# A change to a kernel

A Trainium2 kernel in raw Bass. Each change is traced through the code before it is run; then its result is given, and at the end why.

## The inputs

From the reference program:

~~~python
kernel_name = 'mk_seq_postln_d2_jaxref_r4_71c541'
~~~

The reference program's inputs, by name, type and shape:

~~~text
L0_attn_x: float32 [2, 2048, 256]
L0_attn_Wq: float32 [256, 256]
L0_attn_Wk: float32 [256, 256]
L0_attn_Wv: float32 [256, 256]
L0_attn_Wo: float32 [256, 256]
L0_ffn_weight: float32 [256, 256]
L0_ffn_bias: float32 [256]
L0_ffn_delta_w: float32 [256, 8]
L0_ffn_delta_act: float32 [1]
L1_attn_Wq_down: float32 [256, 1024]
L1_attn_Wk_down: float32 [256, 1024]
L1_attn_Wv_down: float32 [256, 1024]
L1_attn_Wq_up_c: float32 [64, 8]
L1_attn_Wq_up_e: float32 [64, 8]
L1_attn_Wk_up_c: float32 [64, 8]
L1_attn_Wk_up_e: float32 [64, 8]
L1_attn_Wv_up: float32 [64, 16]
L1_attn_Wc: float32 [256, 256]
L1_ffn_wqkv: float32 [2, 256, 1536]
L1_ffn_q_scale: float32 [2, 64]
L1_ffn_k_scale: float32 [2, 64]
L1_ffn_wo: float32 [2, 512, 256]
L1_ffn_ln_g: float32 [2, 256]
L1_ffn_ln_b: float32 [2, 256]
L1_ffn_w1: float32 [2, 256, 1364]
L1_ffn_b1: float32 [2, 1364]
L1_ffn_w2: float32 [2, 682, 256]
L1_ffn_b2: float32 [2, 256]
~~~

## The kernel

This version passes the check below. Parts that the changes do not touch are left out, as marked.

~~~python
from contextlib import ExitStack
import numpy as np
import concourse.bass as bass
from concourse import mybir
F32 = mybir.dt.float32
BF16 = mybir.dt.bfloat16
I32 = mybir.dt.int32
ALU = mybir.AluOpType
ACT = mybir.ActivationFunctionType
AX = mybir.AxisListType
B, T, C = 2, 2048, 256
P = 128
NT = T // P
KT = C // P
CH = 512
NCH = T // CH
TPC = CH // P
NEG = -1e30
EPS = 1e-5
H, D = 16, 16
GH = 4
NG = H // GH
VW = D + 1
PARTS = 3
Q_PART = [0, 0, 1, 0, 1, 2]
K_PART = [0, 1, 0, 2, 1, 0]
NS = len(Q_PART)
KS = NS * D
LAT = 64
BLK = 32
NB = C // BLK
TINY = 1e-30
EXPONENT = 0x7F800000
FP4_MAX = 6.0
ROUND = 1.5 * 2.0 ** 23 * 0.5
DEPTH, LH, LD = 2, 8, 64
INNER = LH * LD
NP = LH // 2
HID = 682
NHT = -(-HID // P)
HLAST = HID - (NHT - 1) * P
ITEMS = [(g, c) for g in range(NG) for c in (range(NCH) if g % 2 == 0 else reversed(range(NCH)))]
STEPS = [(n, g, c, kt) for n, (g, c) in enumerate(ITEMS) for kt in range(TPC * (c + 1))]
DIAGONAL = [s for s, (n, g, c, kt) in enumerate(STEPS) if kt >= TPC * c]
# ... lines 45 to 51 stand in the diff
        own = []
        for j in range(GH):
            own += [(n, (j, 1, i, cc)) for i in range(TPC) for cc in range(c)]
            own += [(n, (j, heads, i, c)) for i, heads in enumerate((4, 2, 1, 1)) if j % heads == 0]
        slots += own[:TURN_LAG] + ([(n - 1, "maxima")] if n else []) + own[TURN_LAG:]
    slots.append((len(ITEMS) - 1, "maxima"))
    fixed = 128
    cost = [fixed + (CH if what == "maxima" or what[3] < ITEMS[n][1] else what[1] * (what[2] + 1) * P)
            for n, what in slots]
    work = [GH * (fixed + CH - max(0, kt - TPC * c) * P) for n, g, c, kt in STEPS]
    slots_to, work_to = np.cumsum(cost), np.concatenate([[0], np.cumsum(work)])
    due = {}
    for n in range(len(ITEMS)):
        first = next(s for s, step in enumerate(STEPS) if step[0] == n)
        due[max(0, first - ROWS_LAG)] = slots.index((n, "maxima")) + 1
    plan, taken = [], 0
    for s in range(len(STEPS) + 1):
        need = max([slots_to[m - 1] - RATE * (work_to[d] - work_to[s]) for d, m in due.items() if d >= s] + [0])
        upto = len(slots) if s == len(STEPS) else max(taken, int(np.searchsorted(slots_to, need)) + (need > 0))
        turn = [(ITEM_END[s - 3], "outputs")] if s - 3 in ITEM_END else []
        plan.append(turn + slots[taken:upto])
        taken = upto
# ... lines 74 to 79 stand in the diff
LOCAL_AHEAD = ["w_q", "w_k", "w_v", "w_o", "tables", "scales", "tab_ready"]
FFN_AHEAD = ["w2_in", "w1_in", "w_zero", "small_in", "h_in"]
class Stage:
    def __init__(self, nc, pool, names):
        self.nc = nc
        names = names.split()
        while len(pool) < len(names):
            pool.append(nc.alloc_semaphore(f"stage_sem{len(pool)}"))
        self.by_name = dict(zip(names, pool))
    def __getitem__(self, name):
        return self.by_name[name]
    def end(self, also=()):
        for s in [*self.by_name.values(), *also]:
            self.nc.sync.sem_clear(s)
        self.nc.all_engine_barrier()
def scratch(k, ctx, side=None):
    def sb(name, shape, dt=F32):
        k["names"].append(name)
        n = k["names"].count(name)
        return ctx.enter_context(k["nc"].sbuf_tensor(name if n == 1 else f"{name}_{n}", shape, dt, side=side))
    return sb
def program(nc, a, out):
    pool = []
    ps = nc.alloc_psum_tensor("banks", [P, 8, CH], F32)
    x = nc.alloc_sbuf_tensor("x_tok", [P, NT + 1, C], F32)
    identf = nc.alloc_sbuf_tensor("identf", [P, P], F32)
    identb = nc.alloc_sbuf_tensor("identb", [P, P], BF16)
    mask_qk = nc.alloc_sbuf_tensor("mask_qk", [P, P], BF16)
    mask_kq = nc.alloc_sbuf_tensor("mask_kq", [P, P], BF16)
    wqk1 = nc.alloc_sbuf_tensor("wqk1", [P, KT, NG, P], F32)
    wrot1 = nc.alloc_sbuf_tensor("wrot1", [P, KT, NG, P], F32)
    wv1 = nc.alloc_sbuf_tensor("wv1", [P, KT, C], F32)
    wq_lin = nc.alloc_sbuf_tensor("wq_lin", [P, KT, C], F32)
    act_factor = nc.alloc_sbuf_tensor("act_factor", [P, 1], F32)
    k = dict(nc=nc, a=a, out=out, pool=pool, ps=ps, x=x, identf=identf, identb=identb, mask_qk=mask_qk,
             mask_kq=mask_kq, wqk1=wqk1, wrot1=wrot1, wv1=wv1, wq_lin=wq_lin, act_factor=act_factor,
             names=[])
    k["ahead"] = {name: nc.alloc_semaphore(f"ahead_{name}") for name in LOCAL_AHEAD + FFN_AHEAD}
    prepare(k)
    with nc.Fori(0, B) as b, ExitStack() as late:
        for layer in range(2):
            causal_attention(k, b, layer, late)
            if layer == 0:
                linear(k)
        sb = scratch(k, late)
        x2, keep = sb("x_mid", [P, NT + 1, C]), sb("x_kept", [P, NT, C])
# ... lines 126 to 130 left out
def prepare(k):
    nc, a, ps, x = k["nc"], k["a"], k["ps"], k["x"]
    identf = k["identf"]
    S = Stage(nc, k["pool"], "consts wdown wup wlin zeroed masks wT wT_out fold built folded copied q chain wlT tan")
    NL = H * LAT // P
    with ExitStack() as ctx:
        sb = scratch(k, ctx)
# ... lines 138 to 149 left out
        with nc.Block() as block:
            @block.sync
            def _(sp):
# ... lines 153 to 155 left out
                for i, n in enumerate(("q", "k", "v")):
                    sp.dma_start(wd[:, i, :, :], a[f"L1_attn_W{n}_down"].rearrange("(t p) n -> p t n", p=P))\
                        .then_inc(S["wdown"], 16)
                for half in range(2):
                    rows = slice(half * LAT, half * LAT + LAT)
                    for i, n in enumerate(("q", "k")):
                        for e, m in enumerate("ce"):
# ... lines 163 to 176 left out
            def _(act):
                act.wait_ge(S["wlin"], 64)
                act.activation(small[0][:, :], dl[:, :], ACT.Tanh, scale=4.0).then_inc(S["tan"], 1)
                act.activation(da[:, :], da[:, :], ACT.Tanh, scale=4.0).then_inc(S["tan"], 1)
                act.wait_ge(S["tan"], 2)
                act.activation(dl[:, :], small[0][:, :], ACT.Exp, scale=0.5 * float(np.log(2.0))).then_inc(S["tan"], 1)
                act.activation(k["act_factor"][:, :], da[:, :], ACT.Exp, scale=0.5 * float(np.log(2.0)))\
# ... lines 184 to 188 left out
            def _(dve):
                dve.wait_ge(S["consts"], 48)
                dve.tensor_copy(k["identb"][:, :], identf[:, :]).then_inc(S["masks"], 1)
                dve.tensor_copy(k["mask_qk"][:, :], masks[:, 0, :]).then_inc(S["masks"], 1)
# ... lines 193 to 208 left out
                for i in range(len(KINDS) * KT):
                    src, kind, dst, qk = KINDS[i // KT]
                    dve.wait_ge(S["fold"], i + 1)
                    bank = ps[:, 4 + i % 2, 0:C]
                    if dst == "wv1":
                        dve.tensor_copy(k["wv1"][:, i % KT, :], bank).then_inc(S["copied"], 1)
                    else:
                        dve.tensor_copy(k[dst][:, i % KT, :, qk * 64:qk * 64 + 64],
                                        bank.rearrange("p (g n) -> p g n", g=NG)).then_inc(S["copied"], 1)
# ... lines 218 to 250 left out
def quantise(dve, done, src, n, big, small, factor, pointer, base=0):
    v = [q[:, :].rearrange("p (n e) -> p n e", e=BLK) for q in big]
    top, scale, inverse = (s[:, :] for s in small)
# ... lines 254 to 260 left out
    step(dve.tensor_reduce(top, src, AX.X, ALU.max, apply_absolute_value=True))
    step(dve.tensor_scalar(top, top, TINY, None, ALU.max))
    step(dve.tensor_scalar(scale.bitcast(I32), top.bitcast(I32), EXPONENT, None, ALU.bitwise_and))
    if pointer is None:
        step(dve.scalar_tensor_tensor(out=scale, in0=scale, scalar=0.25, in1=factor.rearrange("p n o -> p (n o)"),
                                      op0=ALU.mult, op1=ALU.mult))
    else:
        step(dve.tensor_scalar(scale, scale, pointer, 0.25, ALU.mult, ALU.mult))
    step(dve.reciprocal(inverse, scale))
# ... lines 270 to 273 left out
    step(dve.tensor_tensor(big[2][:, :], big[0][:, :], big[1][:, :], ALU.add))
    step(dve.tensor_tensor(big[2][:, :], big[2][:, :], big[1][:, :], ALU.subtract))
    step(dve.tensor_tensor(v[0], v[2], wide(scale), ALU.mult))
    assert count[0] == base + QUANT_STEPS
def causal_attention(k, b, layer, late):
    with ExitStack() as ctx:
        sb = scratch(k, ctx)
# ... lines 281 to 284 left out
        with ExitStack() as inner:
            sb = scratch(k, inner)
            parts, values = sb("parts", [P, NG, PARTS, T], BF16), sb("values", [P, NT, H, VW])
            stacks = sb("stack_q0", [P, NCH, GH, CH], BF16), sb("stack_k0", [P, NCH, GH, CH], BF16)
            project(k, b, layer, xT, parts, values, stacks)
            attend(k, parts, values, o, stacks, wo, k["a"]["L0_attn_Wo" if layer == 0 else "L1_attn_Wc"])
# ... lines 291 to 293 left out
def project(k, b, layer, xT, parts, values, stacks):
    nc, a, ps, x, identf = k["nc"], k["a"], k["ps"], k["x"], k["identf"]
    S = Stage(nc, k["pool"], "x_in w_in tables ones mm ev_act ev_dve v t high rest mid low stacked")
    rot = layer == 1
    NX, NV, NQ = 2 * NCH, NT // 2, NG * NCH
    per = 2 if rot else 1
    jobs = [("x", i) for i in range(NX)] + [("qk", i) for i in range(per * NCH)] + [("v", i) for i in range(NV)] \
        + [("qk", i) for i in range(per * NCH, per * NQ)]
    turns = [turn for u in range(NQ + 1) for turn in
             ((("take", u), ("split", u - 1)) if u != NCH else (("split", u - 1), ("values", 0), ("take", u)))
             if 0 <= turn[1] < NQ]
    place = {job: n for n, job in enumerate(jobs)}
    by_act = [n for n, (kind, i) in enumerate(jobs) if kind != "qk" and i % 2 == 0]
    def emptied(n):
        if n in by_act:
            return S["ev_act"], by_act.index(n) + 1
# ... lines 310 to 312 left out
    with ExitStack() as ctx:
        sb = scratch(k, ctx)
        if rot:
            wqk, wv = k["wqk1"], k["wv1"]
            tab = sb("rope", [P, 2, T])
            prod = sb("prod", [P, 2, 2, CH])
        else:
            wqk, wv = sb("wqk0", [P, KT, NG, P]), sb("wv0", [P, KT, C])
            qscale = sb("qscale", [P, 1])
        vbuf = sb("vbuf", [P, 2, CH])
        rbuf = sb("rbuf", [P, 2, CH])
        with nc.Block() as block:
            @block.sync
            def _(sp):
                if not rot:
                    for c in range(NCH):
# ... lines 329 to 331 left out
                    for t in range(KT):
                        for i, n in enumerate("qk"):
                            sp.dma_start(wqk[:, t, :, i * 64:i * 64 + 64],
                                         a[f"L0_attn_W{n}"][t * P:(t + 1) * P, :].rearrange("p (g n) -> p g n", g=NG))\
                                .then_inc(S["w_in"], 16)
                    sp.dma_start(wv[:, :, :], a["L0_attn_Wv"].rearrange("(t p) n -> p t n", p=P)).then_inc(S["w_in"], 16)
                else:
                    sp.dma_start(tab[:, :, :], a["c_rope"].rearrange("t p n -> p t n")).then_inc(S["tables"], 16)
                for part in ("high", "mid", "low"):
                    sp.wait_ge(S[part], NCH)
                for j in range(GH):
                    load_stack(sp, parts, stacks, 0, j, S["stacked"])
                sp.wait_ge(S["stacked"], 16 * 2 * NS * GH)
            @block.tensor
            def _(pe):
                for n in range(NX):
                    c, t = n // KT, n % KT
                    if not rot and n == 0:
                        pe.wait_ge(S["x_in"], 16 * NCH)
# ... lines 351 to 354 left out
                if not rot:
                    pe.wait_ge(S["w_in"], 16 * 5)
                for n in range(NX, len(jobs)):
                    kind, at = jobs[n]
                    pe.wait_ge(*emptied(n - 8))
                    if kind == "v":
                        for i in range(2):
                            tok = (2 * at + i) * P
# ... lines 363 to 365 left out
                    else:
                        u, r = at // per, at % per
                        g, c = u // NCH, u % NCH
# ... lines 369 to 372 left out
                        for t in range(KT):
                            ins = pe.matmul(ps[:, n % 8, :], w[:, t, g, :], xT[:, t, c * CH:(c + 1) * CH],
                                            start=(t == 0), stop=(t == KT - 1))
                    ins.then_inc(S["mm"], 1)
            def empty_bank(eng, copy, n):
                eng.wait_ge(S["mm"], n + 1)
                kind, v = jobs[n]
                if kind == "x":
                    dst, src = xT[:, n % KT, (n // KT) * CH:(n // KT + 1) * CH], ps[:, n % 8, :]
                else:
                    dst = values[:, 2 * v:2 * v + 2, :, 0:D]
# ... lines 384 to 386 left out
            def _(act):
# ... lines 388 to 392 left out
                for what, u in turns:
                    if what == "values":
                        empty("v")
                    if what == "take":
                        act.wait_ge(*v_ready(u))
                        act.copy(parts[:, u // NCH, 0, (u % NCH) * CH:(u % NCH + 1) * CH], vbuf[:, u % 2, :])\
                            .then_inc(S["high"], 1)
                    if what == "split":
                        m = u
                        act.wait_ge(S["rest"], m + 1)
                        act.copy(parts[:, m // NCH, 1, (m % NCH) * CH:(m % NCH + 1) * CH], rbuf[:, m % 2, :])\
                            .then_inc(S["mid"], 1)
            @block.vector
            def _(dve):
# ... lines 407 to 409 left out
                def empty(kind):
                    for n, job in enumerate(jobs):
# ... lines 412 to 415 left out
                for what, u in turns:
                    if what == "values":
                        empty("v")
                    if what == "take":
                        c = u % NCH
                        if rot:
                            for r in range(2):
# ... lines 423 to 426 left out
                                dve.tensor_tensor(prod[:, u % 2, r, :], ps[:, n % 8, :], tab[:, r, c * CH:(c + 1) * CH],
                                                  ALU.mult).then_inc(S["ev_dve"], 1)
                        else:
                            n = place["qk", u]
                            dve.wait_ge(S["mm"], n + 1)
                            if u >= 2:
                                dve.wait_ge(S["high"], u - 1)
                                dve.wait_ge(S["rest"], u - 1)
                            dve.tensor_scalar(vbuf[:, u % 2, :], ps[:, n % 8, :], qscale[:, 0:1], None, ALU.mult)\
                                .then_inc(S["ev_dve"], 1)
                    if what == "split":
                        m = u
                        dve.wait_ge(S["high"], m + 1)
                        dve.wait_ge(*v_ready(m))
                        if m >= 2:
                            dve.wait_ge(S["low"], m - 1)
                            dve.wait_ge(S["mid"], m - 1)
                        dve.tensor_tensor(rbuf[:, m % 2, :], vbuf[:, m % 2, :],
                                          parts[:, m // NCH, 0, (m % NCH) * CH:(m % NCH + 1) * CH],
                                          ALU.subtract).then_inc(S["rest"], 1)
            @block.gpsimd
            def _(pool):
                pool.memset(values[:, :, :, D:VW], 1.0).then_inc(S["ones"], 1)
                pool.wait_ge(S["ones"], 1)
                pool.memset(stacks[1][KS:KS + PARTS, :, :, :], 1.0).then_inc(S["ones"], 1)
                pool.wait_ge(S["ones"], 2)
                for what, u in turns:
                    if rot and what == "take":
                        pool.wait_ge(*emptied(place["qk", 2 * u + 1]))
                        if u >= 2:
                            pool.wait_ge(S["high"], u - 1)
                            pool.wait_ge(S["rest"], u - 1)
                        pool.tensor_tensor(vbuf[:, u % 2, :], prod[:, u % 2, 0, :], prod[:, u % 2, 1, :], ALU.add)\
                            .then_inc(S["v"], 1)
                    if what == "split":
                        m = u
                        pool.wait_ge(S["rest"], m + 1)
                        pool.wait_ge(S["mid"], m + 1)
                        cols = slice((m % NCH) * CH, (m % NCH + 1) * CH)
                        pool.tensor_tensor(parts[:, m // NCH, 2, cols], rbuf[:, m % 2, :], parts[:, m // NCH, 1, cols],
                                           ALU.subtract).then_inc(S["low"], 1)
    S.end()
def attend(k, parts, values, o, stacks, wo, wo_in):
    nc, ps = k["nc"], k["ps"]
# ... lines 471 to 484 stand in the diff
        mrow = sb("max_rows", [GH * TPC, 2, PARTS, P], BF16)
        rden = sb("rden", [P, TPC * GH])
        with nc.Block() as block:
            @block.sync
            def _(sp):
                sp.dma_start(wo[:, :, :], wo_in.rearrange("(t p) n -> p t n", p=P)).then_inc(S["w_in"], 16)
                for n, (g, c) in enumerate(ITEMS):
                    sp.wait_ge(S["max_split"], 4 * (n + 1))
                    for i in range(PARTS):
                        sp.dma_start(stacks[g % 2][0][KS + i:KS + i + 1, c, :, :], mrow[:, n % 2, i, :])\
                            .then_inc(S[f"rows{n}"], 16)
                    turn = n % NCH - (g > 0)
                    if g + 1 < NG and 0 <= turn < 2:
                        if g:
                            sp.wait_ge(S["bank_read"], SLOTS.index((NCH * g - 1, "outputs")) + 1)
                        for j in range(GH // 2):
                            load_stack(sp, parts, stacks[(g + 1) % 2], g + 1, turn * GH // 2 + j, S[f"stack{g + 1}"])
                sp.wait_ge(S["w_in"], 16)
            @block.gpsimd
            def _(pool):
                pool.memset(stacks[1][1][KS:KS + PARTS, :, :, :], 1.0).then_inc(S["ones_rows"], 1)
                pool.wait_ge(S["ones_rows"], 1)
                for i, s in enumerate(DIAGONAL):
                    off = (STEPS[s][3] - TPC * STEPS[s][2]) * P
                    pool.wait_ge(S["exped"], 2 * s + 4)
                    pool.wait_ge(S["causal"], i)
                    block = probs[:, s % 2, :, off:off + P]
                    pool.affine_select(block, block, [[0, GH], [1, P]], ALU.is_ge, 0.0, base=0, channel_multiplier=-1)\
                        .then_inc(S["causal"], 1)
            @block.tensor
            def _(pe):
                pe.sem_inc(S["pv_done"], 2)
                def first_pass(m):
                    n, what = SLOTS[m]
                    g, c = ITEMS[n]
                    if m >= NFP:
                        pe.wait_ge(S["bank_read"], m - NFP + 1)
                    bank = ps[:, FIRST_PASS + m % NFP, :]
                    if what == "outputs":
                        pe.wait_ge(S["o_out"], n + 1)
                        for i in range(TPC):
                            ins = pe.transpose(bank[:, i * P:(i + 1) * P], osb[:, i * P:(i + 1) * P],
                                               identf[:, :])
                        ins.then_inc(S["scored"], 1)
                        return
                    if what == "maxima":
                        pe.wait_ge(S["max_out"], n + 1)
                        pe.transpose(bank[0:GH * TPC, 0:P], neg_max[:, n % 2, :], identf[:, :]).then_inc(S["scored"], 1)
                        return
                    j0, heads, i, cc = what
                    sq, sk = stacks[g % 2]
                    if g and n % NCH == 0:
                        pe.wait_ge(S[f"stack{g}"], 16 * 2 * NS * GH)
                    diag = cc == c
                    width = (i + 1) * P if diag else CH
# ... lines 540 to 554 stand in the diff
                        pe.wait_ge(S["o_out"], n)
                    pe.wait_ge(S["exped"], 2 * s + 4)
                    if s in DIAGONAL:
# ... lines 558 to 564 stand in the diff
                for m in steps_slots(-1):
                    first_pass(m)
                for s, (n, g, c, kt) in enumerate(STEPS):
                    sq, sk = stacks[g % 2]
                    off = max(0, kt - TPC * c) * P
                    slots = steps_slots(s)
                    at = [len(slots) * i // 4 for i in range(5)]
                    if kt == 0:
                        pe.wait_ge(S[f"rows{n}"], 16 * PARTS)
                        if g:
                            pe.wait_ge(S["ones_rows"], 1)
                    for j in range(GH):
                        if j == 2:
                            for m in slots[at[0]:at[1]]:
                                first_pass(m)
                        if j % 2 == 0:
                            pe.wait_ge(S["exped"], 2 * s + j // 2 + 1)
                        keys = sk[0:KS + PARTS, kt // TPC, j, (kt % TPC) * P:(kt % TPC + 1) * P]
                        ins = pe.matmul(ps[:, SCORE + j, off:CH], keys,
                                        sq[0:KS + PARTS, c, j, off:CH], start=True, stop=True,
                                        skip_group_check=True)
                        if j % 2:
                            ins.then_inc(S["scores_kq"], 1)
                    for m in slots[at[1]:at[3]]:
                        first_pass(m)
                    if s:
                        pv(s - 1)
                    for m in slots[at[3]:]:
                        first_pass(m)
                pv(len(STEPS) - 1)
                for m in steps_slots(len(STEPS)):
                    first_pass(m)
            @block.scalar
            def _(act):
                act.sem_inc(S["exped"], 2)
                def take(n, s):
                    act.wait_ge(S["pv_done"], s + 3)
                    if n:
                        act.wait_ge(S["scored"], SLOTS.index((n - 1, "outputs")) + 1)
                    act.copy(osb[:, :], ps[:, PV, :]).then_inc(S["o_out"], 1)
                for s, (n, g, c, kt) in enumerate(STEPS):
                    off = max(0, kt - TPC * c) * P
                    for half in range(2):
                        act.wait_ge(S["scores_kq"], 2 * s + half + 1)
                        if half == 0:
                            act.wait_ge(S["pv_done"], s + 1)
                        act.activation(probs[:, s % 2, 2 * half:2 * half + 2, off:CH],
                                       ps[:, SCORE + 2 * half:SCORE + 2 * half + 2, off:CH], ACT.Exp)\
                            .then_inc(S["exped"], 1)
                    if s - 1 in ITEM_END:
                        take(ITEM_END[s - 1], s - 1)
                take(len(ITEMS) - 1, len(STEPS) - 1)
# ... lines 617 to 627 stand in the diff
                    dve.wait_ge(S["scored"], m + 1)
                    bank = ps[:, FIRST_PASS + m % NFP, :]
                    if what == "maxima":
                        split_maxima(n, bank)
                        return
                    if what == "outputs":
                        normalise(n, bank)
                        return
                    j, heads, i, cc = what
# ... lines 637 to 645 stand in the diff
                                          .rearrange("p h i c -> p (h i) c"), AX.X, ALU.max,
                                          negate=True).then_inc(S["max_out"], 1)
                def split_maxima(n, bank):
                    f, b = mT, mrow[:, n % 2, :, :]
                    steps = ((b[:, 0, :], f[:, 0, :], None), (f[:, 1, :], f[:, 0, :], b[:, 0, :]),
                             (b[:, 1, :], f[:, 1, :], None), (b[:, 2, :], f[:, 1, :], b[:, 1, :]))
                    dve.wait_ge(S["max_split"], 4 * n)
                    dve.tensor_copy(f[:, 0, :], bank[0:GH * TPC, 0:P]).then_inc(S["bank_read"], 1)
                    dve.wait_ge(S["bank_read"], SLOTS.index((n, "maxima")) + 1)
                    if n >= 2:
                        dve.wait_ge(S[f"rows{n - 2}"], 16 * PARTS)
                    for i, (dst, a, less) in enumerate(steps):
                        dve.wait_ge(S["max_split"], 4 * n + i)
                        if less is None:
                            dve.tensor_copy(dst, a).then_inc(S["max_split"], 1)
                        else:
                            dve.tensor_tensor(dst, a, less, ALU.subtract).then_inc(S["max_split"], 1)
                def normalise(n, bank):
                    g, c = ITEMS[n]
                    if n:
                        dve.wait_ge(S["bank_read"], SLOTS.index((n - 1, "outputs")) + 1)
                    v = bank.rearrange("p (i j d) -> p i j d", i=TPC, j=GH)
                    r = rden[:, :].rearrange("p (i j o) -> p i j o", i=TPC, j=GH)
                    dve.reciprocal(r, v[:, :, :, D:VW]).then_inc(S["recip"], 1)
                    dve.wait_ge(S["recip"], n + 1)
                    dve.tensor_tensor(o[:, c * TPC:(c + 1) * TPC, g * GH * D:(g + 1) * GH * D]
# ... lines 672 to 685 stand in the diff
def load_stack(eng, parts, stack, g, j, done):
    for s in range(NS):
        for dst, part, r0 in ((stack[0], Q_PART[s], 0), (stack[1], K_PART[s], 64)):
            eng.dma_start(dst[s * D:(s + 1) * D, :, j, :], parts[r0 + j * D:r0 + (j + 1) * D, g, part, :]).then_inc(done, 16)
def layer_norm_stats(dve, S, z, tiles, t, summed):
    dve.wait_ge(*summed)
    dve.bn_stats(tiles[0][:, t, :], z).then_inc(S["stats"], 1)
    dve.wait_ge(S["stats"], t + 1)
    dve.bn_aggr(tiles[1][:, t, :], tiles[0][:, t, :]).then_inc(S["aggr"], 1)
def project_out(k, wo, o, layer):
    nc, ps, x, identf = k["nc"], k["ps"], k["x"], k["identf"]
    S = Stage(nc, k["pool"], "turned o_T y summed stats aggr var root rstd shift out act_out")
    SLOT, AHEAD = 4, 2
    with ExitStack() as ctx:
        sb = scratch(k, ctx)
        oT = sb("oT", [P, SLOT, KT, P])
        tiles = norm_scratch(sb)
        with nc.Block() as block:
            if layer:
                @block.sync
                def _(sp):
                    load_local_weights(k, sp, 0)
                @block.gpsimd
                def _(pool):
                    build_tables(k, pool)
            @block.tensor
            def _(pe):
                for t in range(NT + AHEAD):
                    if t < NT:
                        if t >= SLOT:
                            pe.wait_ge(S["o_T"], t - SLOT + 1)
                        for i in range(KT):
                            ins = pe.transpose(ps[:, t % SLOT, i * P:(i + 1) * P], o[:, t, i * P:(i + 1) * P],
                                               identf[:, :])
                        ins.then_inc(S["turned"], 1)
                    if t >= AHEAD:
                        m = t - AHEAD
                        pe.wait_ge(S["o_T"], m + 1)
                        if m >= SLOT:
                            pe.wait_ge(S["summed"], m - SLOT + 1)
                        for i in range(KT):
                            ins = pe.matmul(ps[:, SLOT + m % SLOT, 0:C], oT[:, m % SLOT, i, :], wo[:, i, :],
                                            start=(i == 0), stop=(i == KT - 1))
                        ins.then_inc(S["y"], 1)
            @block.scalar
            def _(act):
                for t in range(NT):
# ... lines 733 to 741 left out
                for c in range(NCH - 2, NCH):
# ... lines 743 to 745 left out
            def _(dve):
                for t in range(NT + 1):
                    if t < NT:
                        dve.wait_ge(S["y"], t + 1)
                        dve.tensor_tensor(x[:, 1 + t, :], ps[:, SLOT + t % SLOT, 0:C], x[:, 1 + t, :], ALU.add)\
# ... lines 751 to 757 left out
                norm_chunk(dve, S, x, tiles, NCH - 1)
    S.end()
BY_ACT = 2
def norm_scratch(sb):
    return sb("stats", [P, NT, 6]), sb("mv", [P, NT, 2]), sb("std", [P, NT]), sb("rstd", [P, NT]), sb("shift", [P, NT])
def norm_variance(dve, S, tiles, c):
    _, mv, std, _, _ = tiles
    dve.wait_ge(S["aggr"], TPC * (c + 1))
    dve.tensor_scalar(std[:, c * TPC:(c + 1) * TPC], mv[:, c * TPC:(c + 1) * TPC, 1], EPS, None, ALU.add)\
# ... lines 767 to 782 left out
def norm_chunk_act(act, S, x, tiles, c):
    _, _, _, rstd, shift = tiles
    act.wait_ge(S["shift"], c + 1)
    for t in range(c * TPC, c * TPC + BY_ACT):
        act.activation(x[:, 1 + t, :], x[:, 1 + t, :], ACT.Identity, bias=shift[:, t:t + 1], scale=rstd[:, t:t + 1])\
            .then_inc(S["act_out"], 1)
def linear(k):
    nc, a, ps, x, identf = k["nc"], k["a"], k["ps"], k["x"], k["identf"]
    S = Stage(nc, k["pool"], "bias_in quantised biased turned xq_T y summed stats aggr var root rstd shift out "
              "act_out")
    with ExitStack() as ctx:
        sb = scratch(k, ctx)
# ... lines 795 to 799 left out
        xqT = sb("xqT", [P, 2, KT, CH])
        tiles = norm_scratch(sb)
        with nc.Block() as block:
# ... lines 803 to 807 left out
            def _(pool):
                pool.wait_ge(S["bias_in"], 16)
                for c in range(NCH):
                    pool.wait_ge(S["quantised"], QUANT_STEPS * (c + 1))
                    xc = x[:, 1 + c * TPC:1 + (c + 1) * TPC, :]
                    pool.tensor_tensor(xc, xc, bias[:, :].rearrange("p (o n) -> p o n", o=1).to_broadcast([P, TPC, C]),
                                       ALU.add).then_inc(S["biased"], 1)
            @block.tensor
            def _(pe):
                for c in range(NCH):
# ... lines 818 to 836 left out
            def _(act):
                for n in range(KT * NCH):
# ... lines 839 to 847 left out
                for c in range(NCH - 2, NCH):
# ... lines 849 to 851 left out
            def _(dve):
                def add(c):
                    dve.wait_ge(S["biased"], c + 1)
                    for i in range(TPC):
                        t = c * TPC + i
                        dve.wait_ge(S["y"], t + 1)
                        dve.tensor_tensor(x[:, 1 + t, :], ps[:, 4 + t % 4, 0:C], x[:, 1 + t, :], ALU.add)\
# ... lines 859 to 863 left out
                for c in range(NCH + 1):
                    if c < NCH:
# ... lines 866 to 872 left out
                    if c:
                        add(c - 1)
                norm_chunk(dve, S, x, tiles, NCH - 1)
    S.end()
def local_weights(k, ctx):
    sb = scratch(k, ctx, side="right")
    return dict(wqkv=sb("wqkv", [P, KT, 3 * INNER]), wo=sb("wo_l", [P, NP, C]), tab=sb("xpos", [P, 4, NT, LD]),
                hscale=sb("hscale", [P, 4, LD]))
def load_local_weights(k, eng, l):
# ... lines 882 to 889 left out
    for i, done in enumerate(("w_q", "w_k", "w_v")):
# ... lines 891 to 894 left out
def build_tables(k, pool):
# ... lines 896 to 898 left out
    for i in range(4):
        t = W["tab"][:, i, :, :]
        pool.tensor_tensor(t, t, W["hscale"][:, i:i + 1, :].to_broadcast([P, NT, LD]), ALU.mult)\
            .then_inc(ahead["tab_ready"], 1)
def ffn_weights(k, ctx):
    sb = scratch(k, ctx)
# ... lines 905 to 913 left out
    row = lambda w: w[l:l + 1, :]
# ... lines 915 to 940 left out
def local_attention(k, l, x2, F, keep):
    nc, a, ps, x, identf, identb = k["nc"], k["a"], k["ps"], k["x"], k["identf"], k["identb"]
    W, early = k["local"], k["ahead"]
    S = Stage(nc, k["pool"], "kept mask_part zero_k masks h_T h_T_out qk_q qk_k v_mm v_out "
              "sq_q sq_k rot_q rot_k sumsq sum_q sum_k inv_n qn kn q_T k_T q_T_out k_T_out scored maxed exped rinv pn "
              "p_T p_T_out pv o_T_out y x_out clamp")
    BH, BQ, BK, BV, BO, BS, BT = 0, 1, 2, 3, 4, 5, 7
    SLOT = 4
    PAIRS = NP * NT
    PROJECTED = ((0, 1), (), (2,), ())
    with ExitStack() as ctx:
        sb = scratch(k, ctx)
# ... lines 953 to 969 left out
        with nc.Block() as block:
# ... lines 971 to 977 left out
            def _(pe):
# ... lines 979 to 986 left out
                def project(w, i):
                    bank, free, done = ((BQ, ("q_T_out", w), "qk_q"), (BK, ("k_T_out", 2 * w), "qk_k"),
# ... lines 989 to 991 left out
                    for t in range(KT):
                        ins = pe.matmul(ps[:, bank, :], hT[:, w % 2, t, 1 - t:P + 1 - t], wqkv[:, t, i * INNER:(i + 1) * INNER],
                                        start=(t == 0), stop=(t == KT - 1))
                    ins.then_inc(S[done], 1)
                def turn_qk(w):
                    for src, bank, ready, done in ((qn, BQ, "qn", "q_T"), (kn, BK, "kn", "k_T")):
                        pe.wait_ge(S[ready], w + 1)
                        for p in range(NP):
                            ins = pe.transpose(ps[:, bank, p * P:(p + 1) * P], src[:, p * P:(p + 1) * P], identf[:, :])
                        ins.then_inc(S[done], 1)
                def scores(n):
# ... lines 1003 to 1006 left out
                    pe.wait_ge(S["exped"], n + 1)
                    s0, s1 = order(w)
                    pe.matmul(ps[:, BS + n % 2, :].rearrange("p (a b n) -> p a b n", a=2, b=2), qT[:, p, :],
                              kbd[:, p, :, s0:s1 + 1:s1 - s0, :], start=True, stop=False, skip_group_check=True)
                    m = lmask[:, 0 if w == 0 else 1 if w % SLOT == 0 else 2]
                    pe.matmul(ps[:, BS + n % 2, :], identb[:, :], m.rearrange("p a b n -> p (a b n)"),
                              start=False, stop=True, skip_group_check=True).then_inc(S["scored"], 1)
# ... lines 1014 to 1020 left out
                def pv(n):
# ... lines 1022 to 1026 left out
                    for i, s in enumerate(order(w)):
                        for h in range(2):
                            ins = pe.matmul(ps[h * LD:(h + 1) * LD, BO, p * P:(p + 1) * P],
                                            v[:, s, (2 * p + h) * LD:(2 * p + h + 1) * LD],
                                            pT[:, n % 2, (2 * h + i) * P:(2 * h + i + 1) * P], start=(i == 0),
                                            stop=(i == 1), skip_group_check=True)
                    if p == NP - 1:
                        ins.then_inc(S["pv"], 1)
                def out(w):
# ... lines 1036 to 1038 left out
                    pe.wait_ge(S["h_T_out"], 2 * min(NT, w + 4))
                    pe.wait_ge(S["x_out"], w)
                    for p in range(NP):
                        ins = pe.matmul(ps[:, BH, C:2 * C], oT[:, p, :], wo[:, p, :], start=(p == 0), stop=(p == NP - 1),
                                        skip_group_check=True)
                    ins.then_inc(S["y"], 1)
                turn_h(0)
                for i, come in enumerate(("w_q", "w_k", "w_v")):
# ... lines 1047 to 1052 left out
                for n in range(PAIRS + 2):
                    w, p = n // NP, n % NP
                    if n < PAIRS:
                        scores(n)
                        if p == 0 and w + 2 < NT:
                            turn_h(w + 2)
                        if w + 1 < NT:
                            for i in PROJECTED[p]:
                                project(w + 1, i)
                        if p == 3:
                            if w + 1 < NT:
# ... lines 1064 to 1070 left out
                out(NT - 1)
            @block.scalar
            def _(act):
                act.sem_inc(S["exped"], 2)
# ... lines 1075 to 1081 left out
                def square(w, i):
                    bank, mm, used, done = ((BQ, "qk_q", "sum_q", "sq_q"), (BK, "qk_k", "sum_k", "sq_k"))[i]
                    act.wait_ge(S[mm], w + 1)
                    act.wait_ge(S[used], w)
                    act.activation(sqr[:, i, :], ps[:, bank, :], ACT.Square).then_inc(S[done], 1)
# ... lines 1087 to 1099 left out
                def exp(n):
                    act.wait_ge(S["maxed"], n + 1)
                    act.wait_ge(S["p_T"], n + 1)
                    for h in range(2):
                        ins = act.activation(pr[:, n % 2, h, :], ps[:, BS + n % 2, h * 2 * P:(h + 1) * 2 * P],
                                             ACT.Exp, bias=nmax[:, n % 2, h:h + 1], accum_out=rsum[:, n % 2, h:h + 1])
                    ins.then_inc(S["exped"], 1)
# ... lines 1107 to 1109 left out
                def o_out(w):
# ... lines 1111 to 1118 left out
                for n in range(PAIRS + 1):
                    w, p = n // NP, n % NP
                    if n < PAIRS:
                        exp(n)
                        if p == 0 and w + 2 < NT:
                            h_out(w + 2)
                        if w + 1 < NT:
# ... lines 1126 to 1134 left out
                    if p == 1 and w:
                        o_out(w - 1)
                o_out(NT - 1)
            @block.gpsimd
            def _(pool):
# ... lines 1140 to 1148 left out
                for w in range(NT):
                    if l == 0 and w:
                        pool.tensor_copy(keep[:, w - 1, :], x[:, w, :]).then_inc(S["kept"], 1)
                    for i, rotated in enumerate(("rot_q", "rot_k")):
# ... lines 1153 to 1156 left out
                        pool.tensor_tensor(pc[:, i, :], pc[:, i, :], psn[:, i, :], ALU.add).then_inc(S["sumsq"], 1)
                if l == 0:
                    pool.tensor_copy(keep[:, NT - 1, :], x[:, NT, :]).then_inc(S["kept"], 1)
            @block.vector
            def _(dve):
# ... lines 1162 to 1164 left out
                own = k["mask_qk"][:, :].rearrange("p (o n) -> p o n", o=1).to_broadcast(two)
# ... lines 1166 to 1172 left out
                QK = ((BQ, "sq_q", "sum_q", "rot_q"), (BK, "sq_k", "sum_k", "rot_k"))
                def squares(w, i):
# ... lines 1175 to 1178 left out
                    dve.tensor_reduce(ssum[:, own], sqr[:, i, :].rearrange("p (h d) -> p h d", h=LH),
                                      AX.X, ALU.add).then_inc(S[sum_], 1)
                    dve.wait_ge(S[sum_], w + 1)
                    dve.tensor_scalar(ssum[:, own], ssum[:, own], 1e-24, None, ALU.max).then_inc(S["clamp"], 1)
                def rotate(w, i):
                    bank, squared, _, done = QK[i]
                    dve.wait_ge(S[squared], w + 1)
                    dve.wait_ge(S["kn"], w)
                    src = ps[:, bank, :].rearrange("p (h d) -> p h d", h=LH)
# ... lines 1188 to 1194 left out
                def normalise(w):
                    dve.wait_ge(S["k_T"], w)
                    for i, (dst, done) in enumerate(((qn, "qn"), (kn, "kn"))):
# ... lines 1198 to 1203 left out
                def maximum(n):
                    dve.wait_ge(S["scored"], n + 1)
                    dve.tensor_reduce(nmax[:, n % 2, :], ps[:, BS + n % 2, :].rearrange("p (h n) -> p h n", h=2),
                                      AX.X, ALU.max, negate=True).then_inc(S["maxed"], 1)
                def scale(n):
                    dve.wait_ge(S["exped"], n + 3)
# ... lines 1210 to 1216 left out
                def add(w):
                    dve.wait_ge(S["y"], w + 1)
                    dve.tensor_tensor(x2[:, w + 1, :], ps[:, BH, C:2 * C], x[:, w + 1, :],
                                      ALU.add).then_inc(S["x_out"], 1)
# ... lines 1221 to 1226 left out
                for n in range(PAIRS):
                    w, p = n // NP, n % NP
                    ahead = w + 1 < NT
# ... lines 1230 to 1234 left out
                    scale(n)
# ... lines 1236 to 1240 left out
                    if p == 3 and w:
                        add(w - 1)
                add(NT - 1)
    S.end([early[name] for name in LOCAL_AHEAD])
def feed_forward(k, l, x2, F):
    nc, a, ps, x, identf = k["nc"], k["a"], k["ps"], k["x"], k["identf"]
    S = Stage(nc, k["pool"], "halves stats mv var rstd normed turned h_T ag gelued hidden y x_sum x_out")
# ... lines 1248 to 1250 left out
    with ExitStack() as ctx:
        sb = scratch(k, ctx)
        w1, w2, b1, lg, lb, b2, hs = (F[name] for name in ("w1", "w2", "b1", "lg", "lb", "b2", "hs"))
        hn, hT = sb("hn", [P, TPC, C]), sb("hnT", [P, KT, CH])
# ... lines 1255 to 1257 left out
        gl = sb("gelu", [P, 2, CH])
        hid = sb("hidden", [P, NHT, CH])
        def loop(emit):
            def f(eng):
                for c in range(NCH):
                    emit(eng, c, c + 1 < NCH)
            return f
        with nc.Block() as block:
            @block.sync
            def _(sp):
                for c in range(1, NCH):
# ... lines 1269 to 1273 left out
            def _(pool):
# ... lines 1275 to 1277 left out
                def emit(pool, c, ahead):
                    def rstd_of(c):
                        pool.wait_ge(S["mv"], TPC * (c + 1))
                        pool.tensor_tensor(var[:, :], mv[:, :, 1], eps[:, :], ALU.add).then_inc(S["var"], 1)
# ... lines 1282 to 1287 left out
                    for i in range(TPC):
# ... lines 1289 to 1291 left out
                        pool.tensor_tensor(xt, xt, b2[:, :], ALU.add)\
# ... lines 1293 to 1299 left out
            def _(pe):
# ... lines 1301 to 1310 left out
                def emit(pe, c, ahead):
                    pe.wait_ge(S["h_T"], KT * (c + 1))
                    for n in range(NHT):
                        pe.wait_ge(S["hidden"], NHT * c + n + 1)
                        for i, bank in enumerate((BG, BA)):
                            for t in range(KT):
                                ins = pe.matmul(ps[:, bank + n % 2, :], w1[:, t, 1 - i, n * P:(n + 1) * P], hT[:, t, :],
# ... lines 1318 to 1332 left out
            def _(act):
                act.wait_ge(early["small_in"], 16 * 7)
                def emit(act, c, ahead):
                    for t in range(KT):
                        act.wait_ge(S["turned"], KT * c + t + 1)
                        act.activation(hT[:, t, :], ps[:, BT + t, :], ACT.Identity, bias=lb[:, t:t + 1],
                                       scale=lg[:, t:t + 1]).then_inc(S["h_T"], 1)
# ... lines 1340 to 1346 left out
            def _(dve):
# ... lines 1348 to 1366 left out
                def emit(dve, c, ahead):
                    for n in range(NHT):
                        dve.wait_ge(S["gelued"], NHT * c + n + 1)
                        dve.scalar_tensor_tensor(out=hid[:, n, :], in0=ps[:, BA + n % 2, :], scalar=b1[:, 0, n:n + 1],
                                                 in1=gl[:, n % 2, :], op0=ALU.add, op1=ALU.mult).then_inc(S["hidden"], 1)
# ... lines 1372 to 1375 left out
                    for i in range(TPC):
                        n = TPC * c + i
                        dve.wait_ge(S["y"], n + 1)
                        dve.tensor_tensor(x[:, n + 1, :], ps[:, BY + i % 2, 0:C],
                                          x2[:, n + 1, :], ALU.add).then_inc(S["x_sum"], 1)
                loop(emit)(dve)
    S.end([early[name] for name in FFN_AHEAD])
def finish(k, b, keep):
    nc, x, out = k["nc"], k["x"], k["out"]
    S = Stage(nc, k["pool"], "summed pool_sum stats aggr var root rstd shift out act_out stored")
    BY_POOL = 3
    with ExitStack() as ctx:
        sb = scratch(k, ctx)
        tiles = norm_scratch(sb)
        with nc.Block() as block:
            @block.gpsimd
            def _(pool):
                for t in range(BY_POOL, NT, 2):
                    pool.tensor_tensor(x[:, 1 + t, :], x[:, 1 + t, :], keep[:, t, :], ALU.add)\
                        .then_inc(S["pool_sum"], 1)
            @block.vector
            def _(dve):
# ... lines 1398 to 1404 left out
                for t in range(NT + 1):
                    if t < BY_POOL or t < NT and t % 2 != BY_POOL % 2:
                        n += 1
                        sums[t] = n
                        dve.tensor_tensor(x[:, 1 + t, :], x[:, 1 + t, :], keep[:, t, :], ALU.add)\
# ... lines 1410 to 1414 left out
                norm_chunk(dve, S, x, tiles, NCH - 1)
            @block.scalar
            def _(act):
                for c in range(NCH):
# ... lines 1419 to 1421 left out
            def _(sp):
                for c in range(NCH):
# ... lines 1424 to 1427 left out
                sp.wait_ge(S["stored"], 16 * NCH)
    S.end()
def constants():
# ... lines 1431 to 1440 left out
    rows = np.tile(head.transpose(0, 2, 1), (1, 2 * GH, 1))
# ... lines 1442 to 1447 left out
    scale = np.concatenate([base[None, :] ** power[:, None]] * 2, axis=1).astype(f)
    sign = np.where(np.arange(LD) < LD // 2, -1.0, 1.0).astype(f)
    tabs = np.stack([8 * np.cos(ang) * scale, 8 * np.sin(ang) * scale * sign, np.cos(ang) / scale,
                     np.sin(ang) / scale * sign])
    tabs = tabs.reshape(4, NT, P, LD).transpose(2, 0, 1, 3)
# ... lines 1453 to 1466 left out
~~~

## The check

Each version is built for the chip and then run in the instruction-level simulator with its race detector on. The run must end, and the outputs must be finite and agree with the reference within bounds. A version can fail by a data race, a semaphore race, a deadlock, NaN or inf, wrong values, a read of memory that it has not written, or a refusal by the build. The simulator fills memory that was never written with NaN and refuses most reads of bytes that still belong to an earlier tile.

## Change 1, to the kernel above

~~~diff
--- before.py
+++ after.py
@@ -45,7 +45,7 @@
 ITEM_END = {s: n for s, (n, g, c, kt) in enumerate(STEPS) if kt == TPC * (c + 1) - 1}
 TURN_LAG = 2
 ROWS_LAG = 4
-RATE = 1.0
+RATE = 1.1
 def first_pass_slots():
     slots = []
     for n, (g, c) in enumerate(ITEMS):
@@ -74,6 +74,7 @@
     plan.append([(len(ITEMS) - 1, "outputs")])
     return sum(plan, []), [0] + [int(n) for n in np.cumsum([len(p) for p in plan])]
 SLOTS, SLOTS_TO = first_pass_slots()
+MASKED = [m for m, (n, what) in enumerate(SLOTS) if len(what) == 4 and what[1] == 1 and what[3] == ITEMS[n][1]]
 LAST_SLOT = {n: m for m, (n, what) in enumerate(SLOTS) if len(what) == 4}
 def steps_slots(s):
     return list(range(SLOTS_TO[s + 1], SLOTS_TO[s + 2]))
@@ -471,14 +472,14 @@
     identf, identb = k["identf"], k["identb"]
     S = Stage(nc, k["pool"], " ".join(f"stack{g}" for g in range(1, NG)) + " "
               + " ".join(f"rows{n}" for n in range(len(ITEMS)))
-              + " causal ones_rows scored bank_read max_out max_split scores_kq exped pv_done cleared o_out values_in recip w_in")
+              + " causal ones_rows scored bank_read max_out max_split scores_kq exped pv_done cleared mask_in o_out recip w_in")
     SCORE, PV, FIRST_PASS, NFP = 0, 4, 5, 3
     with ExitStack() as ctx:
         sb = scratch(k, ctx)
         stacks = [stacks, (sb("stack_q", [P, NCH, GH, CH], BF16), sb("stack_k", [P, NCH, GH, CH], BF16))]
         probs = sb("probs", [P, 2, GH, CH])
-        vcur = sb("values_group", [P, 2, NT, GH, VW])
         osb = sb("o_dims", [P, CH])
+        wide_mask, unread = sb("wide_mask", [P, CH]), sb("masked_scores", [P, 2, CH])
         chunk_max = sb("chunk_max", [P, 2, GH, TPC, NCH])
         neg_max = sb("neg_max", [P, 2, GH * TPC])
         mT = sb("max_rows_f", [GH * TPC, 2, P])
@@ -540,15 +541,13 @@
                     for j in range(heads):
                         out = bank[:, j * width:(j + 1) * width]
                         ins = pe.matmul(out, sq[0:KS, c, j0 + j, i * P:(i + 1) * P], sk[0:KS, cc, j0 + j, 0:width],
-                                        start=True, stop=not diag, skip_group_check=True)
-                        if diag:
+                                        start=True, stop=not (diag and heads > 1), skip_group_check=True)
+                        if diag and heads > 1:
                             ins = pe.matmul(out[:, width - P:width], identb[:, :], k["mask_qk"][:, :], start=False,
                                             stop=True, skip_group_check=True)
                     ins.then_inc(S["scored"], 1)
                 def pv(s):
                     n, g, c, kt = STEPS[s]
-                    if n % NCH == kt == 0:
-                        pe.wait_ge(S["values_in"], g + 1)
                     if kt == 0:
                         if n == 0:
                             pe.wait_ge(S["cleared"], 1)
@@ -558,7 +557,7 @@
                         pe.wait_ge(S["causal"], DIAGONAL.index(s) + 1)
                     off = max(0, kt - TPC * c) * P
                     for j in range(GH):
-                        ins = pe.matmul(ps[32 * j:32 * j + VW, PV, off:CH], vcur[:, g % 2, kt, j, :],
+                        ins = pe.matmul(ps[32 * j:32 * j + VW, PV, off:CH], values[:, kt, g * GH + j, :],
                                         probs[:, s % 2, j, off:CH], start=(kt == 0), stop=(s in ITEM_END),
                                         skip_group_check=True)
                     ins.then_inc(S["pv_done"], 1)
@@ -617,11 +616,9 @@
             @block.vector
             def _(dve):
                 dve.memset(ps[:, PV, :], 0.0).then_inc(S["cleared"], 1)
-                def values_of(g):
-                    if g >= 2:
-                        dve.wait_ge(S["pv_done"], len(STEPS) // NG * (g - 1) + 2)
-                    dve.tensor_copy(vcur[:, g % 2, :, :, :], values[:, :, g * GH:(g + 1) * GH, :])\
-                        .then_inc(S["values_in"], 1)
+                dve.memset(wide_mask[:, 0:CH - P], 0.0).then_inc(S["mask_in"], 1)
+                dve.tensor_copy(wide_mask[:, CH - P:CH], k["mask_qk"][:, :]).then_inc(S["mask_in"], 1)
+                dve.wait_ge(S["mask_in"], 2)
                 def read_bank(m):
                     n, what = SLOTS[m]
                     g, c = ITEMS[n]
@@ -637,9 +634,18 @@
                     if n >= 2:
                         dve.wait_ge(S["max_out"], n - 1)
                     width = (i + 1) * P if cc == c else CH
-                    dve.tensor_reduce(chunk_max[:, n % 2, j:j + heads, i, cc],
-                                      bank[:, 0:heads * width].rearrange("p (h n) -> p h n", h=heads), AX.X,
-                                      ALU.max).then_inc(S["bank_read"], 1)
+                    if m in MASKED:
+                        at = MASKED.index(m)
+                        if at >= 2:
+                            dve.wait_ge(S["bank_read"], MASKED[at - 2] + 1)
+                        dve.tensor_tensor_reduce(out=unread[:, at % 2, 0:width], in0=bank[:, 0:width],
+                                                 in1=wide_mask[:, CH - width:CH], scale=1.0, scalar=-3e38, op0=ALU.add,
+                                                 op1=ALU.max, accum_out=chunk_max[:, n % 2, j, i, cc:cc + 1])\
+                            .then_inc(S["bank_read"], 1)
+                    else:
+                        dve.tensor_reduce(chunk_max[:, n % 2, j:j + heads, i, cc],
+                                          bank[:, 0:heads * width].rearrange("p (h n) -> p h n", h=heads), AX.X,
+                                          ALU.max).then_inc(S["bank_read"], 1)
                     if m == LAST_SLOT[n]:
                         dve.wait_ge(S["bank_read"], m + 1)
                         dve.tensor_reduce(neg_max[:, n % 2, :], chunk_max[:, n % 2, :, :, 0:c + 1]
@@ -672,14 +678,11 @@
                                       .rearrange("p i (j d) -> p i j d", j=GH),
                                       v[:, :, :, 0:D], r.to_broadcast([P, TPC, GH, D]), ALU.mult)\
                         .then_inc(S["bank_read"], 1)
-                values_of(0)
                 for m in steps_slots(-1):
                     read_bank(m)
                 for s, (n, g, c, kt) in enumerate(STEPS):
                     for m in steps_slots(s):
                         read_bank(m)
-                    if (n % NCH, kt) == (1, 4) and g + 1 < NG:
-                        values_of(g + 1)
                 for m in steps_slots(len(STEPS)):
                     read_bank(m)
     S.end()
~~~

### Trace

1. The hunks in order.
   - `RATE` goes from 1.0 to 1.1, which alters the order in `SLOTS` and the counts in `SLOTS_TO`.
   - `MASKED` lists the one-head diagonal slots.
   - The stage drops `values_in` and gains `mask_in`.
   - `vcur` goes. `wide_mask` [P, 512] and `unread` [P, 2, 512] come, both F32 in SBUF.
   - The mask matmul in banks 5 to 7 stays only for `heads > 1`.
   - `pv` loses the `values_in` wait and reads `values[:, kt, g * GH + j, :]`.
   - DVE builds `wide_mask` in place of `values_of`, and masked slots use `tensor_tensor_reduce` into `unread` and `chunk_max`.
   - Both `values_of` calls go.

2. RATE. Can a slot now come too late for its rows? At `s == d` the subtracted term is 1.1 * 0, so `need` is at least `slots_to[m - 1]`. `searchsorted` gives at least m - 1, and `(need > 0)` adds one, so all m slots are taken by plan entry d. `steps_slots(s)` reads plan entry s + 1, so entry d = first - 4 is issued in step first - 5. Items 0 and 1 (first 0 and 4) both land on d = 0, and the later item's larger count overwrites the smaller. The maxima are therefore always issued ahead of the step that waits `rows{n}`, whatever RATE is. A larger RATE only moves slots later within that bound.

3. Does the moved order create a cycle with the outputs slots? For an item ending at step e, its "outputs" sits in plan entry e + 3, hence step e + 2. It waits `o_out` n + 1. ACT's `take` follows the exps of step e + 1 and waits `pv_done` e + 3, and `pv(e)` is issued in step e + 1. All of that precedes step e + 2 on PE. `take` also waits for the previous outputs slot, issued at least four steps earlier. No cycle here.

4. SP's queue. At n = 4g + 1 with g > 0 and g + 1 < NG it waits for outputs of item 4g - 1 before it can send rows 4g + 2. That output is issued in step first(4g) + 1, inside item 4g. DVE could block before it only in `split_maxima(n')` waiting `rows{n' - 2}` with n' - 2 at least 4g + 2, that is, in the next group's maxima. The order has no such slot so early, since a larger RATE only delays. Stack g + 1 is sent after `max_split` of items 4g + 1 and 4g + 2 (items 0 and 1 for g = 0). Its first users are the two slots of item 4g + 4 ahead of maxima 4g + 3, which come later in the order. No cycle.

5. MASKED. "maxima" and "outputs" have lengths 6 and 7, so `len(what) == 4` takes only tuples. Heads by i are (4, 2, 1, 1). Item 0 (c = 0) thus gives i = 2 and 3 for every j: eight entries, widths 384 and 512. Off-diagonal slots have one head too, but `what[3]` is below c, so they are excluded. The PE test `diag and heads > 1` is the exact complement: i = 0, 1 keep the mask matmul and `stop=False` on the first matmul; i = 2, 3 have one matmul with start and stop both true. Every diagonal slot is masked exactly once.

6. Does the mask land on the right columns? For width 384 the operand is `wide_mask[:, 128:512]`: zeros over local 0 to 255 and the mask over 256 to 383. The old matmul added to `out[:, width - P:width]`, also 256 to 383. For width 512 the mask covers 384 to 511. identb times `mask_qk` equals `mask_qk`, copied to F32 without loss, so sums and maxima agree. Start value -3e38 fits fp32 and lies below -1e30 plus any score; no inf arises.

7. Legality of the new operation. in0 is PSUM F32 [P, width]; in1 and out are SBUF F32 of the same width; `accum_out` is [P, 1] through `cc:cc + 1`. The Trainium skill's PSUM page allows a VectorE instruction one tensor input from PSUM, and this has one. Having a single SBUF tensor input, it also cannot be the first party of the quadrant hang. All is F32, so nothing accumulates in low precision.

8. Ordering of the new buffers on DVE. The skill's VectorE page says that issue order does not make a same-engine read after write safe. `wide_mask` is written by two instructions on disjoint columns, each incrementing `mask_in`, and DVE waits 2 before any slot. That closes it. `unread` alternates on `at % 2`; from at = 2 DVE waits `bank_read` at `MASKED[at - 2] + 1`. `bank_read` rises once per slot, in slot order: once in the reduce, once in the first copy of `split_maxima`, once in the final multiply of `normalise`. So slot m completes at m + 1. For at = 2 in item 0 the awaited slot is already behind, so no self-wait arises. Nothing reads `unread`.

9. `chunk_max`. The last slot of an item is (3, 1, 3, c), now a masked one. `dve.wait_ge(S["bank_read"], m + 1)` stands before the reduction into `neg_max`, so the accumulator's write is behind a completion increment. Reuse of half n % 2 stays behind `max_out` n - 1.
   The PE refill of the bank waits `bank_read` m - 2, which the new instruction increments once, as the old did.

10. `values` read by PE. Shape [P, NT, H, VW], so index [kt, g * 4 + j] is [128, 17], as `vcur` held. Who writes it? `project` does: ACT and DVE columns 0 to 15, Pool column 16, all before `S.end()` and its `all_engine_barrier`. It lives in `inner`, which spans `attend`. Nothing in the printed part of `attend` writes it, so no per-group wait is needed. Does a removed wait carry anything else? `values_of` waited `pv_done` only to protect `vcur`, and `values_in` protected only the copy; `cleared` still guards PV's memset. Nothing printed leans on either.

11. Space and names. `vcur` held 2 * 16 * 4 * 17 * 4 = 8704 bytes per partition; the new tiles take 2048 + 4096 = 6144. The stage's name count is unchanged, and no printed line still names `vcur` or `values_in`. Lines 126 to 130 and others are left out, but they are not changed.

12. Weighing. The riskiest new access is the accumulator write to `chunk_max` by the last masked slot, closed by the `bank_read` m + 1 wait; next is PE's direct read of `values`, closed by the barrier in `project`. The remaining doubt is how the builder treats `tensor_tensor_reduce` with a PSUM input, on which the Trainium skill does not say. The forecast is that this version should pass.

Verdict before the run: it passes the check (chance of passing: 86 in 100).

### Result

The version passed the check. It also gave the right result on a Trainium2 chip.

## Why change 1 passed

A near version failed with a data race:

~~~text
RaceCondition: Single-core race (core 0)
WRITE(masked_scores) without proper synchronization with prior op WRITE(masked_scores) which is DVE instruction #89, but this WRITE is only synchronized with DVE instructions through #88.
[cut]
~~~

From that version to this one:

~~~diff
--- before.py
+++ after.py
@@ -75,4 +75,5 @@
     return sum(plan, []), [0] + [int(n) for n in np.cumsum([len(p) for p in plan])]
 SLOTS, SLOTS_TO = first_pass_slots()
+MASKED = [m for m, (n, what) in enumerate(SLOTS) if len(what) == 4 and what[1] == 1 and what[3] == ITEMS[n][1]]
 LAST_SLOT = {n: m for m, (n, what) in enumerate(SLOTS) if len(what) == 4}
 def steps_slots(s):
@@ -634,6 +635,9 @@
                         dve.wait_ge(S["max_out"], n - 1)
                     width = (i + 1) * P if cc == c else CH
-                    if cc == c and heads == 1:
-                        dve.tensor_tensor_reduce(out=unread[:, m % 2, 0:width], in0=bank[:, 0:width],
+                    if m in MASKED:
+                        at = MASKED.index(m)
+                        if at >= 2:
+                            dve.wait_ge(S["bank_read"], MASKED[at - 2] + 1)
+                        dve.tensor_tensor_reduce(out=unread[:, at % 2, 0:width], in0=bank[:, 0:width],
                                                  in1=wide_mask[:, CH - width:CH], scale=1.0, scalar=-3e38, op0=ALU.add,
                                                  op1=ALU.max, accum_out=chunk_max[:, n % 2, j, i, cc:cc + 1])\
~~~

The easiest place to break was `unread`, two halves of scratch that successive masked slots overwrite and nothing reads. No data dependence orders those writes, and the skill's VectorE page, which speaks of a read after a write, says the DRAIN between two DVE instructions does not make even that safe on one engine.

The waits that already existed fall one slot short. Before DVE reads slot m it waits `scored` m + 1. PE issued that slot after `pe.wait_ge(S["bank_read"], m - NFP + 1)`, that is m - 2, which proves slots 0 to m - 3 read. Slot m - 2 is not covered.

The near version chose its half with `m % 2`, so slot m could overwrite what slot m - 2 wrote. In item 0 slots 2, 3, 4 and 5 are all masked, so slot 4 against slot 2 is the likely first pair. The message fits: the prior write is DVE `#89`, yet the new one is synchronized only through `#88`, one short.

This version counts masked slots and waits `dve.wait_ge(S["bank_read"], MASKED[at - 2] + 1)`. `bank_read` rises once per slot in DVE order, so that value means the previous write to the same half has completed. Slot 4 has `at` 2 and waits for 3, which slot 2 supplies. The rule for two writes comes from the message; the missing slot comes from the code.

The trace in hindsight. Step 8 decided it: `unread` alternates on `at % 2`, and the wait at `MASKED[at - 2] + 1` covers the earlier write. It did not show why the line is needed: the bank refill wait of step 9 proves only slots up to m - 3. Step 12 ranked the `chunk_max` write as riskiest, while the near version broke on `unread`.

Recounted and right: widths 384 and 512, eight masked slots in item 0, 8704 and 6144 bytes, and outputs at step e + 2 for every item but the last. Step 3 is false for the last item: its "outputs" is appended by the final `plan.append`, as plan entry e + 2, and issued in step e + 1, after `pv(len(STEPS) - 1)`. The previous outputs slot then lies three steps earlier, not four. There is still no cycle. 

The doubt in step 12 about `tensor_tensor_reduce` with a PSUM input is settled for this form: it built, passed the simulator, and gave the right result on the chip. Step 6 took the contents of `mask_qk` and `identb` as given, since the lines that load them are left out; the pass agrees with it.

To carry over. When a change adds write-only scratch that one engine reuses in rotation, check that a completion wait covers the previous write to the same part. A wait meant for a ring of three banks leaves a ring of two one slot short.
